# A change to a kernel

A Trainium2 kernel in raw Bass. Each change is traced through the code before it is run; then its result is given, and at the end why.

## The inputs

The reference program's inputs, by name, type and shape:

~~~text
x: float32 [1250, 512]
src: int32 [40000]
dst: int32 [40000]
edge_attr_32: float32 [40000, 32]
edge_attr_4: float32 [40000, 4]
L0_gnn_W_pre0: float32 [128, 128]
L0_gnn_b_pre0: float32 [128]
L0_gnn_W_pre1: float32 [128, 128]
L0_gnn_W_nd0: float32 [128, 128]
L0_gnn_b_nd0: float32 [128]
L0_gnn_W_nd1: float32 [128, 128]
L0_gnn_W_g1: float32 [256, 256]
L0_gnn_b_g1: float32 [256]
L0_gnn_W_g2: float32 [256, 256]
L0_gnn_b_g2: float32 [256]
L0_gnn_W_f1: float32 [32, 32]
L0_gnn_W_f2: float32 [32, 512]
L0_gnn_W_s1: float32 [384, 32]
L0_gnn_W_s2: float32 [32, 512]
L0_gnn_W_o0: float32 [128, 128]
L0_gnn_b_o0: float32 [128]
L0_gnn_W_o1: float32 [128, 128]
L0_ffn_router_w: float32 [8, 512]
L0_ffn_router_b: float32 [8]
L0_ffn_fc1_w: float32 [8, 2048, 512]
L0_ffn_fc1_b: float32 [8, 2048]
L0_ffn_fc2_w: float32 [8, 512, 1024]
L0_ffn_fc2_b: float32 [8, 512]
~~~

## The kernel

This version passes the check below. Parts that the changes do not touch are left out, as marked.

~~~python
import math
from contextlib import ExitStack
import numpy as np
import concourse.bass as bass
from concourse import mybir
F32 = mybir.dt.float32
F32R = mybir.dt.float32r
F16 = mybir.dt.float16
BF16 = mybir.dt.bfloat16
I32 = mybir.dt.int32
ALU = mybir.AluOpType
ACT = mybir.ActivationFunctionType
AXIS = mybir.AxisListType
N, D, E = 1250, 512, 40000
MUL = 128
# ... lines 16 to 18 left out
EC = E // EP
# ... lines 20 to 24 left out
ROW = 3 * MUL + 4 * MUL
# ... lines 26 to 28 left out
NEXP = 8
FF = 1024
EPS = 1e-5
TILE = 256
TILE_BITS = 8
CHUNK = 3 * D + 2
UNITS = (2 * N - NEXP) // 128 + NEXP
SMALLS = NEXP - 1
BIGS = (UNITS - SMALLS) // 2
TILES = BIGS + SMALLS
SLOTS = BIGS * TILE + SMALLS * 128
ORDER = (0, 1, 10, 2, 11, 3, 12, 4, 5, 13, 6, 14, 7, 15, 8, 9, 16)
def wait(eng, sem, value):
    if isinstance(value, int) and value <= 0:
        return
    eng.wait_ge(sem, value)
def prepare(nc, a, keep, scratch):
# ... lines 46 to 52 left out
    with ExitStack() as ctx:
        def sb(name, shape, dt=F32):
            return ctx.enter_context(nc.sbuf_tensor(name, shape, dt))
# ... lines 56 to 99 left out
        xT = sb("xT", [128, G, 4, NG])
# ... lines 101 to 140 left out
        xT_ready = sem("xT_ready")
# ... lines 142 to 173 left out
        def _(sp):
            sp.dma_start(a_int[:, :], a["src"].rearrange("(p c) -> p c", p=EP)).then_inc(a_in, 16)
            sp.dma_start(keep["x"][:, :, :], a["x"].rearrange("(g p) d -> p g d", p=NG)).then_inc(x_in, 16)
            for t in range(G):
                rows = scratch["rows"][t * NG:(t + 1) * NG, :]
                sp.wait_ge(row_pre, t + 1)
                sp.dma_start(rows[:, 0:3 * MUL], brow[t % 2][:, :]).then_inc(row_out[t % 2], 16)
                sp.wait_ge(acc_ready, t + 1)
                sp.dma_start(rows[:, 3 * MUL:ROW], keep["acc"][:, t, :]).then_inc(row_out[t % 2], 16)
            for k in range(2):
                sp.wait_ge(row_out[k], 32 * (G // 2))
# ... lines 185 to 212 left out
        def _(dve):
# ... lines 214 to 261 left out
            for t in range(G):
                dve.tensor_scalar(keep["acc"][:, t, :], keep["x"][:, t, :], mv[:, t, 0:1], rstd[:, t:t + 1],
                                  ALU.subtract, ALU.mult).then_inc(xn_ready, 1)
# ... lines 265 to 302 left out
            dve.tensor_copy(keep["w2"][:, 0, :], w2_raw[:, :]).then_inc(split_hi, 1)
            dve.wait_ge(split_hi, 1)
            link(dve.tensor_tensor(keep["w2"][:, 1, :], w2_raw[:, :], keep["w2"][:, 0, :].bitcast(F32), ALU.subtract))
            def node(t):
# ... lines 307 to 309 left out
                dve.tensor_tensor(keep["tab"][:, t, 1, :], ps_pre[t % 2][:, :, :].rearrange("p a b -> p (a b)"),
                                  keep["tab"][:, t, 0, :].bitcast(F32), ALU.subtract).then_inc(tab_done, 1)
                dve.wait_ge(g_ready, 2 * t + 2)
                wait(dve, nd_ps, t)
                dve.tensor_tensor(xgT[:, :, :], xT[:, t, 1:4, :], gT[:, 1:2, :].to_broadcast([128, 3, NG]),
                                  ALU.mult).then_inc(xg_ready, 1)
# ... lines 316 to 322 left out
        def _(act):
# ... lines 324 to 345 left out
            act.activation(std1[:, :], std[:, :], ACT.Copy, bias=1.0).then_inc(std1_done, 1)
# ... lines 347 to 361 left out
            def turned(t):
                act.wait_ge(xT_ps, t + 1)
                act.activation(xT[:, t, :, :], ps_xT[:, :, :], ACT.Copy).then_inc(xT_ready, 1)
# ... lines 365 to 374 left out
            def node(t):
# ... lines 376 to 380 left out
                for c in range(2):
                    act.activation(hT[:, c, :], ps_g1[:, c, :], ACT.Silu, bias=bg1[:, c:c + 1]).then_inc(h_ready, 1)
# ... lines 383 to 385 left out
                act.activation(keep["tab"][:, t, 0, :], pre[:, :, :].rearrange("p a b -> p (a b)"), ACT.Copy
                               ).then_inc(tab_hi, 1)
                wait(act, row_out[t % 2], 32 * (t // 2))
                act.activation(brow[t % 2][:, :], pre[:, 0:3, :].rearrange("p a b -> p (a b)"), ACT.Copy).then_inc(row_pre, 1)
# ... lines 390 to 400 left out
                act.activation(keep["acc"][:, t, :], ps_nd[:, :, :].rearrange("p a b -> p (a b)"), ACT.Copy
# ... lines 402 to 405 left out
        def _(pe):
# ... lines 407 to 422 left out
            def turned(t):
                pe.wait_ge(xn_ready, t + 1)
                wait(pe, xT_ready, t)
# ... lines 426 to 428 left out
                for m in range(3):
                    ins = pe.transpose(ps_xT[:, 1 + m, :], xn_t[:, MUL:D].rearrange("p (u m) -> p m u", m=3)[:, m, :],
# ... lines 431 to 436 left out
            def node(t):
                pe.wait_ge(xT_ready, t + 1)
                wait(pe, p0_ready, t)
                pe.matmul(ps_p0, wpre0[:, :], xT[:, t, 0, :], start=True, stop=True).then_inc(p0_ps, 1)
                pe.wait_ge(n1_ready, 1)
                wait(pe, h_ready, 2 * t)
                for c in range(2):
                    pe.matmul(ps_g1[:, c, :], wg1[:, 0, c * 128:(c + 1) * 128], xT[:, t, 0, :], start=True, stop=False)
# ... lines 445 to 447 left out
                for m in range(3):
                    pe.matmul(ps_pre[t % 2][:, m, :], xT[:, t, 1 + m, :], wpre1[:, :], start=True, stop=True)
# ... lines 450 to 474 left out
def edges(nc, a, keep, scratch):
    U, V, R = 5, 6, 10
    with ExitStack() as ctx:
        def sb(name, shape, dt=F32):
            return ctx.enter_context(nc.sbuf_tensor(name, shape, dt))
# ... lines 480 to 485 left out
        rows = [sb(f"rows{k}", [128, 2, ROW]) for k in range(V)]
        q0s = [sb(f"q0s{k}", [NG, 2, MUL], F32R) for k in range(U)]
        recT = [sb(f"recT{k}", [3 * HID, 128]) for k in range(U)]
        ohT = [sb(f"ohT{k}", [NG, 2, 128], F32R) for k in range(U)]
# ... lines 490 to 501 left out
        v3 = sb("v3", [128, 2, 3, MUL])
# ... lines 503 to 510 left out
        ps_s = ps("ps_s", [128, 2, 4 * MUL])
        ps_sum = ps("ps_sum", [NG, 4 * MUL])
        rec_landed = [sem(f"rec_landed{k}") for k in range(U)]
        rows_landed = [sem(f"rows_landed{k}") for k in range(V)]
# ... lines 515 to 521 stand in the diff
            return 0 <= s < STEPS
        def iterations(body):
            for s in range(-9, STEPS + 1):
                body(s)
# ... lines 526 to 528 left out
        def _(sp):
            def tables(s):
                k = s % U
                g = group_of(sp, s)
                wait(sp, S["hid_done"], s - U + 1)
                sp.dma_start(q0s[k][:, :, :].unsqueeze(1).bitcast(F32),
                             keep["tab"][:, bass.ds(g, 1), :, 3 * MUL:4 * MUL].bitcast(F32)).then_inc(q0_landed[k], 16)
            def body(s):
                if exists(s + 5):
# ... lines 538 to 540 left out
        def _(pool):
# ... lines 542 to 544 left out
            def records(s):
                wait(pool, S["out1_done"], 2 * (s - R + 1))
                wait(pool, S["oh_ready"], s - R + 1)
                for t in range(2):
                    pool.indirect_dma_start(
                        out=rec[s % R][:, t, 0:REC], out_offset=None, in_=a["rec"],
                        in_offset=bass.IndirectOffsetOnAxis(ap=keep["ids"][:, 2 * s + t:2 * s + t + 1], axis=0)
                    ).then_inc(rec_landed[s % U], 16)
# ... lines 553 to 574 stand in the diff
                    records(s + 9)
            for s in range(2):
                records(s)
# ... lines 578 to 585 left out
        def _(dve):
# ... lines 587 to 589 left out
                dve.memset(sign[32 * q:32 * q + 32, :], -1.0 if lo else 1.0).then_inc(S["rows_set"], 1)
            def weights(s):
                for t in range(2):
# ... lines 593 to 600 stand in the diff
                k = s % V
                dve.wait_ge(rows_landed[k], 32 * (s // V + 1))
                dve.wait_ge(S["a_ready"], s + 1)
                wait(dve, S["ip_ps"], s)
                dve.tensor_tensor(prod[:, :, :], ps_a[:, :, 0:3 * MUL], rows[k][:, :, 0:3 * MUL],
                                  ALU.mult).then_inc(S["prod_ready"], 1)
            def total(s):
                g = group_of(dve, s)
                dve.wait_ge(S["tile_summed"], 2 * s + 2)
                wait(dve, S["acc_done"], s)
                acc_g = keep["acc"][:, bass.ds(g, 1), :]
                dve.tensor_tensor(acc_g, ps_sum[:, :].unsqueeze(1), acc_g, ALU.add).then_inc(S["acc_done"], 1)
            def split(s):
                dve.wait_ge(S["zc_ready"], s + 1)
                wait(dve, S["s_ps"], 2 * s)
                dve.scalar_tensor_tensor(z[:, :, :].rearrange("p a b -> p (a b)"), ssp[:, :], is_lo[:, :],
                                         zc[:, :].bitcast(F32), ALU.mult, ALU.add).then_inc(S["z_ready"], 1)
# ... lines 618 to 630 left out
            def scalars(s):
                k = s % V
                dve.wait_ge(S["w_ready"], 2 * s + 2)
                wv = w[:, :, :].rearrange("p t (a b u) -> p t a b u", a=2, b=2)[:, :, :, 0, :]
                x0 = rows[k][:, :, 3 * MUL:4 * MUL].unsqueeze(2).to_broadcast([128, 2, 2, MUL])
                wait(dve, S["tile_summed"], 2 * s)
                u = feat[:, :, :].rearrange("p t (b u) -> p t b u", b=5)[:, :, 0:5:4, :]
                dve.tensor_tensor(u, wv, x0, ALU.mult).then_inc(S["u_ready"], 1)
            def halves(s):
                dve.wait_ge(S["prod_ready"], s + 1)
# ... lines 641 to 660 stand in the diff
                                                   rec[c][:, t, SH + 1 + m:SH + 2 + m], v3[:, t, m, :], ALU.mult, ALU.add)
                ins.then_inc(S["out1_done"], 1)
            def body(s):
                if exists(s + 1):
                    split(s + 1)
                if exists(s):
                    weights(s)
                if exists(s + 3):
# ... lines 669 to 686 stand in the diff
        def _(act):
            act.preload_act_table_set("natural_log_exp_and_others")
            act.wait_ge(S["rows_set"], 8)
# ... lines 690 to 698 left out
            def rounded(s):
                act.wait_ge(S["ssp_ready"], s + 1)
                wait(act, S["z_ready"], s)
                act.activation(zc[:, :], ssp[:, :], ACT.Copy, scale=sign[:, :]).then_inc(S["zc_ready"], 1)
            def filters(s, t):
                c = s % R
                n = 2 * s + t
                wait(act, S["w_ready"], n - 1)
                act.wait_ge(S["f_ps"], n + 1)
                act.activation(fs[:, t, 0:2 * MUL], ps_f[:, 0:2 * MUL], ACT.Copy,
                               scale=rec[c][:, t, SH:SH + 1]).then_inc(S["fs_ready"], 1)
                act.activation(fs[:, t, 2 * MUL:4 * MUL], ps_f[:, 2 * MUL:4 * MUL], ACT.Copy).then_inc(S["fs_ready"], 1)
            def terms(s, t):
                k, c = s % V, s % R
                act.wait_ge(rows_landed[k], 32 * (s // V + 1))
                wait(act, S["dot2_ready"], s - 1)
                for m in range(3):
                    act.activation(term[s % 2][:, m, t, :], rows[k][:, t, (4 + m) * MUL:(5 + m) * MUL], ACT.Copy,
                                   scale=rec[c][:, t, SH + 1 + m:SH + 2 + m]).then_inc(S["term_ready"], 1)
            def inner(s):
                act.wait_ge(S["ip_ps"], s + 1)
                wait(act, S["hid_done"], s)
                act.activation(ipT[:, :, :], ps_hi[:, 2:4, :], ACT.Copy, scale=1.0 / 3.0).then_inc(S["ip_ready"], 1)
            def transposed(s):
                k = s % U
                act.wait_ge(S["tr_done"], s + 1)
                wait(act, S["hid_done"], s - U + 1)
                act.activation(ohT[k][:, :, :], ps_tr[0:NG, 1:3, :], ACT.Copy).then_inc(S["ohT_ready"], 1)
                act.activation(recT[k][:, :], ps_tr[0:3 * HID, 0, :], ACT.Copy).then_inc(S["recT_ready"], 1)
            def onehots(s):
                c = s % R
                act.wait_ge(rec_landed[s % U], 32 * (s // U + 1))
# ... lines 731 to 736 left out
                wait(act, S["tile_summed"], 2 * (s - R + 1))
                act.activation(oh[c][:, :, :], off[:, :, :], ACT.Relu, scale=-1.0, bias=1.0).then_inc(S["oh_ready"], 1)
            def body(s):
                if exists(s + 1):
                    filters(s + 1, 0)
                if exists(s + 5):
                    transposed(s + 5)
                if exists(s + 2):
                    rounded(s + 2)
                if exists(s + 3):
                    inner(s + 3)
                if exists(s + 1):
                    filters(s + 1, 1)
                    terms(s + 1, 0)
                if exists(s + 3):
                    softplus(s + 3)
                if exists(s + 1):
                    terms(s + 1, 1)
                if exists(s + 7):
# ... lines 756 to 758 left out
        def _(pe):
            def transposes(s):
                c = s % R
                pe.wait_ge(rec_landed[s % U], 32 * (s // U + 1))
# ... lines 763 to 768 left out
            def receivers(s, g):
                k = s % U
                pe.wait_ge(S["ohT_ready"], s + 1)
                wait(pe, S["prod_ready"], s)
                for t in range(2):
                    for h in range(2):
                        ins = pe.matmul(ps_a[:, t, 0:3 * MUL].unsqueeze(1).unsqueeze(1), ohT[k][:, t, :],
                                        keep["tab"][:, bass.ds(g, 1), h:h + 1, 0:3 * MUL], start=(h == 0), stop=(h == 1))
                ins.then_inc(S["a_ready"], 1)
# ... lines 778 to 785 left out
            def hidden(s):
                k = s % U
                ps_hid = ps_hi[:, 0:2, :].rearrange("p a b -> p (a b)")
                pe.wait_ge(S["recT_ready"], s + 1)
                pe.wait_ge(q0_landed[k], 16 * (s // U + 1))
# ... lines 791 to 799 left out
            def filters(s, t):
# ... lines 801 to 803 left out
                wait(pe, S["w_ready"], n - 1)
                for h in range(2):
                    f = pe.matmul(ps_f[:, :], z[0:64, t, :], keep["w2"][0:64, h, :], start=(h == 0), stop=(h == 1))
                    if h == 1:
                        f.then_inc(S["f_ps"], 1)
                    ins = pe.matmul(ps_s[:, t, :], z[64:128, t, :], keep["w2"][64:128, h, :], start=(h == 0), stop=(h == 1))
                ins.then_inc(S["s_ps"], 1)
            def sums(s, t):
                c = s % R
                if t == 0:
                    wait(pe, S["acc_done"], s)
                    pe.wait_ge(S["w4_ready"], s + 1)
                pe.wait_ge(S["out1_done"], 2 * s + t + 1)
                pe.matmul(ps_sum[:, :], oh[c][:, t, :], feat[:, t, 0:4 * MUL], start=(t == 0), stop=False)
                pe.matmul(ps_sum[:, 0:MUL], oh[c][:, t, :], w4[:, t, :], start=False, stop=(t == 1)
                          ).then_inc(S["tile_summed"], 1)
            def body(s):
                if exists(s - 1):
                    sums(s - 1, 1)
                if exists(s + 1):
                    filters(s + 1, 0)
                if exists(s + 4):
                    g = group_of(pe, s + 4)
                if exists(s + 5):
                    transposes(s + 5)
                if exists(s + 4):
                    receivers(s + 4, g)
                if exists(s + 3):
                    inner(s + 3)
                if exists(s + 1):
# ... lines 834 to 841 left out
        def sb(name, shape, dt=F32):
            return ctx.enter_context(nc.sbuf_tensor(name, shape, dt))
# ... lines 844 to 848 left out
def route(nc, a, keep, scratch, plan):
    with ExitStack() as ctx:
        def sb(name, shape, dt=F32):
            return ctx.enter_context(nc.sbuf_tensor(name, shape, dt))
# ... lines 853 to 898 left out
        S = {n: ctx.enter_context(nc.semaphore(n)) for n in names.split()}
        block = ctx.enter_context(nc.Block())
        def has(t):
            return not isinstance(t, int) or t < G
# ... lines 903 to 911 left out
        def _(sp):
            for dst, src in ((wo0[:, :], a["L0_gnn_W_o0"]), (wo1[:, :], a["L0_gnn_W_o1"]),
# ... lines 914 to 916 left out
                sp.dma_start(dst, src).then_inc(S["params_in"], 16)
            sp.wait_ge(S["zeros_set2"], 1)
            slots = scratch["x_slots"].rearrange("(k p f) d -> k p (f d)", p=128, f=3)
            for i in range(SLOTS // 384):
                sp.dma_start(slots[i], zero_slots[:, :]).then_inc(S["filled2"], 16)
# ... lines 922 to 947 left out
        def _(dve):
# ... lines 949 to 981 left out
            def normed(t, k):
                wait(dve, S["x3T_ps"], t - 1)
                wait(dve, S["x3_done"], t - 1)
                dve.tensor_scalar(x3s[k][:, :].unsqueeze(1), keep["x"][:, bass.ds(t, 1), :], mean[:, bass.ds(t, 1)],
                                  rstd[:, bass.ds(t, 1)], ALU.subtract, ALU.mult).then_inc(S["x3s_ready"], 1)
            def router(t, k):
                dve.wait_ge(S["x3s_ready"], t + 1)
                dve.tensor_scalar(x3[:, bass.ds(t, 1), :], x3s[k][:, :].unsqueeze(1), 1.0, None, ALU.mult
                                  ).then_inc(S["x3_done"], 1)
                if has(t + 2):
                    normed(t + 2, k)
                dve.wait_ge(S["l_ps"], t + 1)
                dve.tensor_scalar(logit[:, bass.ds(t, 1), :], ps_l[k][:, :].unsqueeze(1), 1.0, None, ALU.mult
# ... lines 995 to 1002 left out
            dve.tensor_tensor(gap[:, 0, :], top[:, :, 1], top[:, :, 0], ALU.subtract).then_inc(S["gap_ready"], 1)
# ... lines 1004 to 1019 left out
            link(dve.tensor_tensor(plan["weight"][:, 1, :], gap[:, 1, :], plan["weight"][:, 0, :], ALU.mult))
# ... lines 1021 to 1028 left out
            link(dve.tensor_tensor(small[:, 5:7, :], small[:, 3:5, :], small[:, 1:3, :], ALU.subtract))
            dve.scalar_tensor_tensor(small[:, 7, :], ps_cnt[:, 0, :], -1.0, small[:, 5, :], ALU.add, ALU.add)
            dve.scalar_tensor_tensor(small[:, 8, :], ps_cnt[:, 0, :], -1.0, small[:, 1, :], ALU.mult, ALU.add)
            link(dve.tensor_tensor(small[:, 0, :], small[:, 3, :], small[:, 6, :], ALU.add))
            def by_expert(k):
                return small[:, k, :].unsqueeze(2).to_broadcast([NG, NEXP, 2 * G])
            dve.tensor_scalar(small[:, 0, :], small[:, 0, :], -1.0, float(SLOTS - 128), ALU.mult, ALU.add)
            link(dve.tensor_tensor(odd[:, :, :], rank[:, :, :], by_expert(8), ALU.is_gt))
            dve.tensor_tensor(odd[:, :, :], odd[:, :, :], by_expert(0), ALU.mult)
            link(dve.tensor_tensor(rank[:, :, :], rank[:, :, :], by_expert(7), ALU.add))
            link(dve.tensor_tensor(rank[:, :, :], rank[:, :, :], odd[:, :, :], ALU.add))
            link(dve.tensor_tensor(rank[:, :, :], rank[:, :, :], hit[:, :, :], ALU.mult))
# ... lines 1041 to 1045 left out
            def reached(rows, k, n):
                return (rows.unsqueeze(2).to_broadcast([1, n, NEXP - 1]),
                        small[0:1, k, 1:NEXP].unsqueeze(1).to_broadcast([1, n, NEXP - 1]), ALU.is_ge)
            dve.tensor_tensor(reach[:, :, :], *reached(big_row[:, 0:TILES], 5, TILES))
            dve.tensor_tensor(reach_odd[:, :, :], *reached(odd_row[:, :], 6, SMALLS))
            link(dve.tensor_scalar(by_odd[:, 1, :], odd_row[:, :], small[0:1, 4, NEXP - 1:NEXP], None, ALU.is_lt))
            dve.tensor_reduce(by_pair[:, :], reach[:, :, :], AXIS.X, ALU.add)
            link(dve.tensor_reduce(by_odd[:, 0, :], reach_odd[:, :, :], AXIS.X, ALU.add))
            link(dve.tensor_tensor(by_odd[:, 2, :], by_odd[:, 0, :], by_pair[:, BIGS:TILES], ALU.subtract))
            link(dve.tensor_tensor(by_odd[:, 3, :], by_odd[:, 2, :], by_odd[:, 1, :], ALU.mult))
            link(dve.tensor_tensor(by_pair[:, BIGS:TILES], by_pair[:, BIGS:TILES], by_odd[:, 3, :], ALU.add))
            link(dve.tensor_copy(plan["tile_expert"][:, :], by_pair[:, :]))
        @block.scalar
        def _(act):
            def linear(t, k):
                act.wait_ge(S["accT_ps"], t + 1)
                wait(act, S["o_ps"], t - 1)
                act.activation(accT[k][:, :, :], ps_T[k][:, :, :], ACT.Copy).then_inc(S["accT_ready"], 1)
# ... lines 1064 to 1067 left out
            def router(t, k):
                act.wait_ge(S["x3T_ps"], t + 1)
                wait(act, S["l_ps"], t - 1)
                act.activation(x3Ts[k][:, :, :], ps_T[k][:, :, :], ACT.Copy).then_inc(S["x3T_ready"], 1)
# ... lines 1072 to 1075 left out
        def _(pe):
# ... lines 1077 to 1082 left out
            def linear(t, k):
                if has(t + 1):
# ... lines 1085 to 1102 left out
            def router(t, k):
                if has(t + 1):
# ... lines 1105 to 1116 left out
            pe.matmul(ps_cnt[:, 1, :], onesq[:, :], small[:, 0, :], start=True, stop=True).then_inc(S["prefixed2"], 1)
def experts(nc, a, keep, scratch, plan, out):
    FC = FF // 128
    U = 2
# ... lines 1121 to 1130 stand in the diff
        def ps(name, shape, dt=F32):
            return ctx.enter_context(nc.psum_tensor(name, shape, dt))
        def sem(name):
            return ctx.enter_context(nc.semaphore(name))
        raw = [sb(f"raw{i}", [128, CHUNK]) for i in range(FC)]
        w1 = [sb(f"w1_{i}", [128, 2, 2 * D], F32R) for i in range(4)]
# ... lines 1137 to 1142 stand in the diff
        is_lo = sb("is_lo3", [2, 1])
        sign = sb("sign3", [2, 1])
        ones_f = sb("ones_f3", [2, 128])
# ... lines 1146 to 1152 stand in the diff
        ps_h = [ps(f"ps_h{i}", [128, 2, TILE]) for i in range(4)]
# ... lines 1154 to 1160 stand in the diff
        yg_in = [sem(f"yg_in{i}") for i in range(YG)]
        stored = sem("stored")
# ... lines 1163 to 1172 stand in the diff
                e = sp.value_load(plan["tile_expert"][0:1, ORDER[s]:ORDER[s] + 1], min_val=0, max_val=NEXP - 1)
                wait(sp, S["xT_ps"], UNIT[s])
# ... lines 1175 to 1181 stand in the diff
                load(s, s % U)
            for t in range(G):
                sp.wait_ge(S["x4_done"], t + 1)
                sp.dma_start(out[t * NG:(t + 1) * NG, :], keep["x"][:, t, :]).then_inc(stored, 16)
            sp.wait_ge(stored, 16 * G)
        @block.gpsimd
        def _(pool):
            pool.wait_ge(y_out, 16 * TILES)
            for t in range(G):
                if t >= YG:
                    pool.wait_ge(S["x4_done"], t - YG + 1)
                for i in range(2):
                    pool.indirect_dma_start(
                        out=yg[t % YG][:, i, :], out_offset=None, in_=scratch["y_slots"],
                        in_offset=bass.IndirectOffsetOnAxis(ap=plan["slot"][:, i, t:t + 1], axis=0)
                    ).then_inc(yg_in[t % YG], 16)
        @block.scalar
# ... lines 1199 to 1243 stand in the diff
            act.activation(ones2[:, :], ones_f[:, :], ACT.Copy).then_inc(S["ones_ready"], 1)
            tokens(0, 0)
            for f in range(LAG):
                w1_hi(0, f)
                w2_hi(0, f)
            for s in range(TILES):
                body(s, s % U)
            results(TILES - 1)
            act.wait_ge(y_out, 16 * TILES)
        @block.vector
        def _(dve):
            dve.memset(is_lo[:, :], 1.0).then_inc(S["set3"], 1)
            dve.memset(sign[:, :], -1.0).then_inc(S["set3"], 1)
            dve.memset(ones_f[:, :], 1.0).then_inc(S["set3"], 1)
            dve.wait_ge(S["set3"], 3)
            dve.memset(is_lo[0:1, :], 0.0).then_inc(S["set3"], 1)
            dve.memset(sign[0:1, :], 1.0).then_inc(S["set3"], 1)
# ... lines 1261 to 1267 stand in the diff
                    dve.wait_ge(S["w2_hi"], n + 1)
# ... lines 1269 to 1299 stand in the diff
            tokens(0, 0)
            for f in range(LAG):
                w_lo(0, f)
            for s in range(TILES):
                body(s, s % U)
            for t in range(G):
                dve.wait_ge(yg_in[t % YG], 32 * (t // YG + 1))
                x_t = keep["x"][:, t, :]
                dve.scalar_tensor_tensor(x_t, yg[t % YG][:, 0, :], plan["weight"][:, 0, t:t + 1], x_t,
                                         ALU.mult, ALU.add).then_inc(S["x4_first"], 1)
                dve.wait_ge(S["x4_first"], t + 1)
                dve.scalar_tensor_tensor(x_t, yg[t % YG][:, 1, :], plan["weight"][:, 1, t:t + 1], x_t,
                                         ALU.mult, ALU.add).then_inc(S["x4_done"], 1)
        @block.tensor
# ... lines 1314 to 1348 stand in the diff
                if f == 0:
# ... lines 1350 to 1368 stand in the diff
            transposes(0)
# ... lines 1370 to 1376 stand in the diff
def program(nc, a, out):
    with ExitStack() as ctx:
        keep = {}
        def sb(name, shape, dt=F32):
            keep[name] = ctx.enter_context(nc.sbuf_tensor(name, shape, dt))
        scratch = {"x_slots": nc.dram_tensor("x_slots", (SLOTS, D), F32, kind="Internal").ap(),
                   "y_slots": nc.dram_tensor("y_slots", (SLOTS, D), F32, kind="Internal").ap(),
                   "rows": nc.dram_tensor("node_rows", (N, ROW), F32, kind="Internal").ap()}
        sb("x", [NG, G, D])
        sb("acc", [NG, G, D])
        sb("ident", [128, 128])
        sb("half", [128, 1])
        with ExitStack() as gnn:
# ... lines 1390 to 1396 left out
            sb("w2", [128, 2, 4 * MUL], F32R)
# ... lines 1398 to 1401 left out
def kernel(**inputs):
# ... lines 1403 to 1407 left out
    at = (c // (EC // 2) << 15) + (MARK0 + c % (EC // 2) << 7) + p
    rec = np.zeros((1 << 16, REC), np.float32)
    rec[:, A_ID] = -1.0
    rec[at, A_ID] = i["src"].astype(np.float32)
    rec[at, B_ID] = i["dst"].astype(np.int32).view(np.float32)
    rec[at, SH:SH + 4] = i["edge_attr_4"]
    rec[at, ATTR:ATTR + 32] = i["edge_attr_32"]
# ... lines 1415 to 1422 left out
    w1 = i["L0_ffn_fc1_w"].reshape(NEXP, 2, fc, 128, 4, 128).transpose(0, 2, 5, 4, 1, 3).reshape(NEXP, fc, 128, 2 * D)
    w2 = i["L0_ffn_fc2_w"].reshape(NEXP, D, fc, 128).transpose(0, 2, 3, 1)
    b1 = i["L0_ffn_fc1_b"].reshape(NEXP, 2, fc, 128).transpose(0, 2, 3, 1)
    i["wc"] = np.ascontiguousarray(np.concatenate([w1, w2, b1], axis=-1))
    i["b2"] = np.ascontiguousarray(np.stack([i["L0_ffn_fc2_b"]] * 2, axis=1))
# ... lines 1428 to 1430 left out
    out = nc.dram_tensor("out_x", (N, D), F32, kind="ExternalOutput").ap()
    program(nc, a, out)
    return _run(nc, [arrays], core_ids=[0]).results[0]["out_x"]
~~~

## The check

Each version is built for the chip and then run in the instruction-level simulator with its race detector on. The run must end, and the outputs must be finite and agree with the reference within bounds. A version can fail by a data race, a semaphore race, a deadlock, NaN or inf, wrong values, a read of memory that it has not written, or a refusal by the build. The simulator fills memory that was never written with NaN and refuses most reads of bytes that still belong to an earlier tile.

## Change 1, to the kernel above

~~~diff
--- before.py
+++ after.py
@@ -515,7 +515,7 @@
         q0_landed = [sem(f"q0_landed{k}") for k in range(U)]
         names = ("pad_set rows_set off_ready oh_ready tr_done recT_ready ohT_ready a_ready prod_ready pair_ready ip_ps "
                  "ip_ready hid_done abs_ready exp_ready ln_ready ssp_ready zc_ready z_ready f_ps s_ps fs_ready w_ready term_ready dot1_ready dot2_ready "
-                 "u_ready v3_ready v3_second w4_ready out1_done tile_summed acc_done")
+                 "u_ready v3_ready w4_ready out1_done tile_summed acc_done")
         S = {n: sem(n) for n in names.split()}
         block = ctx.enter_context(nc.Block())
         def exists(s):
@@ -553,22 +553,23 @@
             def gather(s):
                 k = s % V
                 pool.wait_ge(rec_landed[s % U], 32 * (s // U + 1))
-                wait(pool, S["v3_second"], s - V + 1)
+                wait(pool, S["u_ready"], s - V + 1)
                 wait(pool, S["term_ready"], 6 * (s - V + 1))
                 for t in range(2):
                     pool.indirect_dma_start(
                         out=rows[k][:, t, :], out_offset=None, in_=scratch["rows"],
                         in_offset=bass.IndirectOffsetOnAxis(ap=rec[s % R][:, t, B_ID:B_ID + 1].bitcast(I32), axis=0)
                     ).then_inc(rows_landed[k], 16)
-            def vectors(s):
+            def vectors(s, t):
                 k = s % V
-                pool.wait_ge(S["w_ready"], 2 * s + 1)
-                wait(pool, S["out1_done"], 2 * s - 1)
-                pool.tensor_tensor(v3[:, 0, :, :], rows[k][:, 0, 4 * MUL:ROW].rearrange("p (m u) -> p m u", m=3),
-                                   w[:, 0, MUL:2 * MUL].unsqueeze(1).to_broadcast([128, 3, MUL]),
+                pool.wait_ge(S["w_ready"], 2 * s + t + 1)
+                wait(pool, S["out1_done"], 2 * s + t - 1)
+                pool.tensor_tensor(v3[:, t, :, :], rows[k][:, t, 4 * MUL:ROW].rearrange("p (m u) -> p m u", m=3),
+                                   w[:, t, MUL:2 * MUL].unsqueeze(1).to_broadcast([128, 3, MUL]),
                                    ALU.mult).then_inc(S["v3_ready"], 1)
             def body(s):
-                vectors(s)
+                vectors(s, 0)
+                vectors(s, 1)
                 if exists(s + 5):
                     gather(s + 5)
                 if exists(s + 9):
@@ -593,8 +594,8 @@
                     n = 2 * s + t
                     dve.wait_ge(S["fs_ready"], 2 * n + 2)
                     dve.wait_ge(S["s_ps"], n + 1)
+                    wait(dve, S["v3_ready"], n - 1)
                     if t == 0:
-                        wait(dve, S["v3_ready"], s)
                         wait(dve, S["w4_ready"], s)
                     dve.tensor_tensor(w[:, t, :], ps_s[:, t, :], fs[:, t, :], ALU.mult).then_inc(S["w_ready"], 1)
             def products(s):
@@ -641,20 +642,13 @@
                 wait(dve, S["ip_ps"], s)
                 dve.tensor_tensor(pair[:, :, :], prod[:, :, 0:MUL], prod[:, :, MUL:2 * MUL],
                                   ALU.add).then_inc(S["pair_ready"], 1)
-            def second_vectors(s):
-                k = s % V
-                dve.tensor_tensor(v3[:, 1, :, :], rows[k][:, 1, 4 * MUL:ROW].rearrange("p (m u) -> p m u", m=3),
-                                  w[:, 1, MUL:2 * MUL].unsqueeze(1).to_broadcast([128, 3, MUL]),
-                                  ALU.mult).then_inc(S["v3_second"], 1)
             def fourth(s):
                 dve.wait_ge(S["dot2_ready"], s + 1)
                 dve.tensor_tensor(w4[:, :, :], dot[:, 1, :, :], w[:, :, 3 * MUL:4 * MUL], ALU.mult).then_inc(S["w4_ready"], 1)
             def outputs(s, t):
                 c = s % R
-                if t == 1:
-                    dve.wait_ge(S["v3_second"], s + 1)
+                dve.wait_ge(S["v3_ready"], 2 * s + t + 1)
                 if t == 0:
-                    dve.wait_ge(S["v3_ready"], s + 1)
                     dve.wait_ge(S["u_ready"], s + 1)
                 for m in range(3):
                     ins = dve.scalar_tensor_tensor(feat[:, t, (1 + m) * MUL:(2 + m) * MUL], feat[:, t, 4 * MUL:5 * MUL],
@@ -669,18 +663,16 @@
                     products(s + 3)
                 if exists(s - 1):
                     total(s - 1)
+                if exists(s + 3):
+                    halves(s + 3)
                 if exists(s + 2):
                     softplus(s + 2)
                 if exists(s):
                     dot1(s)
-                if exists(s + 3):
-                    halves(s + 3)
-                if exists(s):
+                    scalars(s)
                     dot2(s)
-                    scalars(s)
-                    second_vectors(s)
+                    outputs(s, 0)
                     fourth(s)
-                    outputs(s, 0)
                     outputs(s, 1)
             iterations(body)
         @block.scalar
@@ -1121,10 +1113,12 @@
     LAG = 2
     YG = G // 2
     HI, LO = 0, 1
-    SIZE = [2 if k < BIGS else 1 for k in ORDER]
+    LARGE = [k < BIGS for k in ORDER]
+    SIZE = [2 if large else 1 for large in LARGE]
     START = [k * TILE if k < BIGS else BIGS * TILE + (k - BIGS) * 128 for k in ORDER]
     UNIT = [sum(SIZE[:s]) for s in range(TILES + 1)]
-    ONES = [SIZE[:s].count(1) * FC for s in range(TILES + 1)]
+    LARGES = [sum(LARGE[:s]) for s in range(TILES + 1)]
+    LITTLE = [s - LARGES[s] for s in range(TILES + 1)]
     with ExitStack() as ctx:
         def sb(name, shape, dt=F32):
             return ctx.enter_context(nc.sbuf_tensor(name, shape, dt))
@@ -1137,6 +1131,8 @@
         w2 = [sb(f"w2_{i}", [128, 2, D], F32R) for i in range(FC)]
         xs = sb("xs_tile", [128, 2, D])
         xT = [sb(f"xT_{i}", [128, 2, 4, TILE], F32R) for i in range(U)]
+        x32 = [sb(f"x32_{i}", [128, 4, 128]) for i in range(U)]
+        a32 = [sb(f"a32_{i}", [128, 128]) for i in range(4)]
         b2_in = [sb(f"b2_in{i}", [2, D]) for i in range(U)]
         b2c = sb("b2c", [2, D], F32R)
         b2 = [sb(f"b2_{i}", [2, D], F32R) for i in range(U)]
@@ -1146,7 +1142,6 @@
         ones2 = sb("ones2", [2, 128], F32R)
         gate = sb("gate", [128, 2, TILE])
         act_f = sb("act_f", [128, 2, TILE])
-        both = [sb(f"both{i}", [128, 2, 128]) for i in range(2)]
         act_a = [sb(f"act_a{i}", [128, 2, TILE], F32R) for i in range(4)]
         y = sb("y", [128, 2, D])
         yg = [keep["acc"][:, 2 * i:2 * i + 2, :] for i in range(YG)]
@@ -1154,7 +1149,7 @@
         ps_y = [ps(f"ps_y{i}", [128, D]) for i in range(2)]
         ps_x = [ps(f"ps_x{i}", [128, 4, 128]) for i in range(2)]
         names = ("set3 ones_ready xT_ps xT_hi xT_ready b2c_ready b2_ready w1_hi w1_ready w2_hi w2_ready gate_ready h_ps "
-                 "both_ready a_ready a_hi a_split y_ps y_ready x4_first x4_done xs_in")
+                 "x32_ready chunk_done a_ready a_hi a_split y_ps y_ready x4_first x4_done xs_in")
         S = {n: sem(n) for n in names.split()}
         raw_in = [sem(f"raw_in{i}") for i in range(FC)]
         y_out = sem("y_out")
@@ -1163,10 +1158,13 @@
         block = ctx.enter_context(nc.Block())
         def has(s):
             return 0 <= s < TILES
+        def split(s):
+            return has(s) and LARGE[s]
         def rows_of(table, s):
             return table[START[s]:START[s] + 128 * SIZE[s], :].rearrange("(j p) d -> p j d", p=128)
         def chunk(s, f):
-            return s + f // FC, f % FC, s * FC + f
+            s, f = s + f // FC, f % FC
+            return s, f, LARGES[s] * FC + f
         @block.sync
         def _(sp):
             def load(s, k):
@@ -1175,7 +1173,10 @@
                 sp.dma_start(xs[:, 0:SIZE[s], :], rows_of(scratch["x_slots"], s)).then_inc(S["xs_in"], 16)
                 sp.dma_start(b2_in[k][:, :], a["b2"][bass.ds(e, 1)].rearrange("e p d -> p (e d)")).then_inc(S["xs_in"], 16)
                 for f in range(FC):
-                    wait(sp, S["a_ready"], s * FC + f - FC + 1)
+                    if split(s - 1):
+                        sp.wait_ge(S["a_ready"], (s - 1) * FC + f + 1)
+                    elif has(s - 1):
+                        sp.wait_ge(S["chunk_done"], LITTLE[s - 1] * FC + f + 1)
                     sp.dma_start(raw[f][:, :], a["wc"][bass.ds(e, 1), f:f + 1].rearrange("e f p w -> p (e f w)")
                                  ).then_inc(raw_in[f], 16)
             for s in range(TILES):
@@ -1199,45 +1200,48 @@
         def _(act):
             def w1_hi(s, f):
                 s, f, _ = chunk(s, f)
-                if has(s):
+                if split(s):
                     act.wait_ge(raw_in[f], 16 * s + 16)
                     act.activation(w1[f % 4][:, HI, :], raw[f][:, 0:2 * D], ACT.Copy).then_inc(S["w1_hi"], 1)
             def w2_hi(s, f):
                 s, f, _ = chunk(s, f)
-                if has(s):
+                if split(s):
                     act.activation(w2[f][:, HI, :], raw[f][:, 2 * D:3 * D], ACT.Copy).then_inc(S["w2_hi"], 1)
             def tokens(s, k):
                 for j in range(SIZE[s]):
                     act.wait_ge(S["xT_ps"], UNIT[s] + j + 1)
-                    act.activation(xT[k][:, HI, :, j * 128:(j + 1) * 128], ps_x[j][:, :, :], ACT.Copy).then_inc(S["xT_hi"], 1)
+                    if LARGE[s]:
+                        act.activation(xT[LARGES[s] % U][:, HI, :, j * 128:(j + 1) * 128], ps_x[j][:, :, :], ACT.Copy
+                                       ).then_inc(S["xT_hi"], 1)
+                    else:
+                        act.activation(x32[LITTLE[s] % U][:, :, :], ps_x[j][:, :, :], ACT.Copy).then_inc(S["x32_ready"], 1)
                 wait(act, S["b2_ready"], s)
                 act.wait_ge(S["xs_in"], 32 * s + 32)
                 act.activation(b2c[:, :], b2_in[k][:, :], ACT.Copy, scale=sign[:, :]).then_inc(S["b2c_ready"], 1)
             def results(s):
                 wait(act, y_out, 16 * s)
                 for j in range(SIZE[s]):
-                    act.wait_ge(S["y_ps"], UNIT[s] + j + 1)
+                    if LARGE[s]:
+                        act.wait_ge(S["y_ps"], 2 * LARGES[s] + j + 1)
+                    else:
+                        act.wait_ge(S["chunk_done"], LITTLE[s + 1] * FC)
                     act.activation(y[:, j, :], ps_y[j][:, :], ACT.Copy).then_inc(S["y_ready"], 1)
                 act.wait_ge(S["y_ready"], UNIT[s + 1])
                 act.dma_start(rows_of(scratch["y_slots"], s), y[:, 0:SIZE[s], :]).then_inc(y_out, 16)
             def body(s, k):
                 for f in range(FC):
                     n = s * FC + f
+                    act.wait_ge(S["h_ps"], n + 1)
                     t = 128 * SIZE[s]
-                    if SIZE[s] == 2:
-                        act.wait_ge(S["h_ps"], n + 1)
-                        h1 = ps_h[f % 4][:, 0, :]
-                    else:
-                        act.wait_ge(S["both_ready"], ONES[s] + f + 1)
-                        h1 = both[f % 2][:, 0, :]
-                    act.activation(gate[:, f % 2, 0:t], h1, ACT.Silu,
+                    act.activation(gate[:, f % 2, 0:t], ps_h[f % 4][:, 0, 0:t], ACT.Silu,
                                    bias=raw[f][:, 3 * D:3 * D + 1]).then_inc(S["gate_ready"], 1)
                     w1_hi(s, f + LAG)
-                    act.wait_ge(S["a_ready"], n + 1)
-                    act.activation(act_a[f % 4][:, HI, 0:t], act_f[:, f % 2, 0:t], ACT.Copy).then_inc(S["a_hi"], 1)
-                    w2_hi(s, f + LAG)
+                    if LARGE[s]:
+                        act.wait_ge(S["a_ready"], n + 1)
+                        act.activation(act_a[f % 4][:, HI, :], act_f[:, f % 2, :], ACT.Copy).then_inc(S["a_hi"], 1)
                     if f == LAG - 1 and has(s - 1):
                         results(s - 1)
+                    w2_hi(s, f + LAG)
                     if f == 5 and has(s + 1):
                         tokens(s + 1, (k + 1) % U)
             act.wait_ge(S["set3"], 5)
@@ -1261,7 +1265,7 @@
             dve.wait_ge(S["set3"], 5)
             def w_lo(s, f):
                 s, f, n = chunk(s, f)
-                if has(s):
+                if split(s):
                     dve.wait_ge(S["w1_hi"], n + 1)
                     dve.tensor_tensor(w1[f % 4][:, LO, :], raw[f][:, 0:2 * D], w1[f % 4][:, HI, :].bitcast(F32),
                                       ALU.subtract).then_inc(S["w1_ready"], 1)
@@ -1269,31 +1273,27 @@
                     dve.tensor_tensor(w2[f][:, LO, :], raw[f][:, 2 * D:3 * D], w2[f][:, HI, :].bitcast(F32),
                                       ALU.subtract).then_inc(S["w2_ready"], 1)
             def tokens(s, k):
-                for j in range(SIZE[s]):
-                    dve.wait_ge(S["xT_hi"], UNIT[s] + j + 1)
+                for j in range(2 if LARGE[s] else 0):
+                    dve.wait_ge(S["xT_hi"], 2 * LARGES[s] + j + 1)
                     at = slice(j * 128, (j + 1) * 128)
-                    dve.tensor_tensor(xT[k][:, LO, :, at], ps_x[j][:, :, :], xT[k][:, HI, :, at].bitcast(F32),
+                    x = xT[LARGES[s] % U]
+                    dve.tensor_tensor(x[:, LO, :, at], ps_x[j][:, :, :], x[:, HI, :, at].bitcast(F32),
                                       ALU.subtract).then_inc(S["xT_ready"], 1)
                 dve.wait_ge(S["b2c_ready"], s + 1)
                 dve.scalar_tensor_tensor(b2[k][:, :], b2_in[k][:, :], is_lo[:, :], b2c[:, :].bitcast(F32),
                                          ALU.mult, ALU.add).then_inc(S["b2_ready"], 1)
-            def add_halves(s, f):
-                dve.wait_ge(S["h_ps"], s * FC + f + 1)
-                dve.tensor_reduce(both[f % 2][:, :, :], ps_h[f % 4][:, :, :].rearrange("p h (i t) -> p h t i", i=2),
-                                  AXIS.X, ALU.add).then_inc(S["both_ready"], 1)
             def body(s, k):
                 for f in range(FC):
                     n = s * FC + f
+                    dve.wait_ge(S["gate_ready"], n + 1)
                     t = 128 * SIZE[s]
-                    if SIZE[s] == 1:
-                        add_halves(s, f)
-                    dve.wait_ge(S["gate_ready"], n + 1)
-                    h2 = ps_h[f % 4][:, 1, :] if SIZE[s] == 2 else both[f % 2][:, 1, :]
-                    dve.scalar_tensor_tensor(act_f[:, f % 2, 0:t], h2, raw[f][:, 3 * D + 1:3 * D + 2],
+                    product = act_f[:, f % 2, :] if LARGE[s] else a32[f % 4][:, :]
+                    dve.scalar_tensor_tensor(product, ps_h[f % 4][:, 1, 0:t], raw[f][:, 3 * D + 1:3 * D + 2],
                                              gate[:, f % 2, 0:t], ALU.add, ALU.mult).then_inc(S["a_ready"], 1)
-                    dve.wait_ge(S["a_hi"], n + 1)
-                    dve.tensor_tensor(act_a[f % 4][:, LO, 0:t], act_f[:, f % 2, 0:t],
-                                      act_a[f % 4][:, HI, 0:t].bitcast(F32), ALU.subtract).then_inc(S["a_split"], 1)
+                    if LARGE[s]:
+                        dve.wait_ge(S["a_hi"], LARGES[s] * FC + f + 1)
+                        dve.tensor_tensor(act_a[f % 4][:, LO, :], act_f[:, f % 2, :],
+                                          act_a[f % 4][:, HI, :].bitcast(F32), ALU.subtract).then_inc(S["a_split"], 1)
                     w_lo(s, f + LAG)
                     if f == 5 and has(s + 1):
                         tokens(s + 1, (k + 1) % U)
@@ -1314,35 +1314,33 @@
         def _(pe):
             def transposes(s):
                 pe.wait_ge(S["xs_in"], 32 * s + 32)
-                wait(pe, S["xT_ready"], UNIT[s])
+                wait(pe, S["xT_ready"], 2 * LARGES[s])
+                wait(pe, S["x32_ready"], LITTLE[s])
                 for j in range(SIZE[s]):
                     for c in range(4):
                         ins = pe.transpose(ps_x[j][:, c, :], xs[:, j, c * 128:(c + 1) * 128], keep["ident"][:, :])
                     ins.then_inc(S["xT_ps"], 1)
             def up(s, k, f):
                 n = s * FC + f
-                if f == 0:
-                    pe.wait_ge(S["xT_ready"], UNIT[s + 1])
-                pe.wait_ge(S["w1_ready"], n + 1)
+                if LARGE[s]:
+                    pe.wait_ge(S["xT_ready"], 2 * LARGES[s] + 2)
+                    pe.wait_ge(S["w1_ready"], LARGES[s] * FC + f + 1)
+                else:
+                    pe.wait_ge(S["x32_ready"], LITTLE[s] + 1)
+                    pe.wait_ge(raw_in[f], 16 * s + 16)
                 wait(pe, S["a_ready"], n - 3)
                 for h in range(2):
                     for c in range(4):
-                        at = (2 * c + h) * 128
-                        if SIZE[s] == 2:
+                        at = slice((2 * c + h) * 128, (2 * c + h + 1) * 128)
+                        if LARGE[s]:
                             for i, x in ((HI, HI), (HI, LO), (LO, HI)):
-                                ins = pe.matmul(ps_h[f % 4][:, h, :], w1[f % 4][:, i, at:at + 128], xT[k][:, x, c, :],
+                                ins = pe.matmul(ps_h[f % 4][:, h, :], w1[f % 4][:, i, at], xT[LARGES[s] % U][:, x, c, :],
                                                 start=(c == 0 and i == x), stop=(c == 3 and i == LO))
                         else:
-                            for i in (HI, LO) if c < 3 else (LO, HI):
-                                if i == HI:
-                                    ins = pe.matmul(ps_h[f % 4][:, h, :].rearrange("p (i t) -> p i t", i=2),
-                                                    w1[f % 4][:, HI, at:at + 128], xT[k][:, :, c, 0:128],
-                                                    start=(c == 0), stop=(c == 3))
-                                else:
-                                    ins = pe.matmul(ps_h[f % 4][:, h, 128:256], w1[f % 4][:, LO, at:at + 128],
-                                                    xT[k][:, HI, c, 0:128], start=False, stop=False)
+                            ins = pe.matmul(ps_h[f % 4][:, h, 0:128], raw[f][:, at], x32[LITTLE[s] % U][:, c, :],
+                                            start=(c == 0), stop=(c == 3))
                 ins.then_inc(S["h_ps"], 1)
-            def down(s, k, f):
+            def down(s, f):
                 s, f, n = chunk(s, f)
                 if not has(s):
                     return
@@ -1350,19 +1348,25 @@
                     wait(pe, S["y_ready"], UNIT[s])
                     pe.wait_ge(S["b2_ready"], s + 1)
                     for j in range(SIZE[s]):
-                        pe.matmul(ps_y[j][:, :], ones2[:, :], b2[k][:, :], start=True, stop=False)
-                pe.wait_ge(S["w2_ready"], n + 1)
-                pe.wait_ge(S["a_split"], n + 1)
-                for j in range(SIZE[s]):
-                    for i, v in ((HI, HI), (HI, LO), (LO, HI)):
-                        ins = pe.matmul(ps_y[j][:, :], act_a[f % 4][:, i, j * 128:(j + 1) * 128], w2[f][:, v, :],
-                                        start=False, stop=(f == FC - 1 and i == LO))
-                    if f == FC - 1:
-                        ins.then_inc(S["y_ps"], 1)
+                        pe.matmul(ps_y[j][:, :], ones2[:, :], b2[s % U][:, :], start=True, stop=False)
+                last = f == FC - 1
+                if LARGE[s]:
+                    pe.wait_ge(S["w2_ready"], n + 1)
+                    pe.wait_ge(S["a_split"], n + 1)
+                    for j in range(2):
+                        for i, v in ((HI, HI), (HI, LO), (LO, HI)):
+                            ins = pe.matmul(ps_y[j][:, :], act_a[f % 4][:, i, j * 128:(j + 1) * 128], w2[f][:, v, :],
+                                            start=False, stop=(last and i == LO))
+                        if last:
+                            ins.then_inc(S["y_ps"], 1)
+                else:
+                    pe.wait_ge(S["a_ready"], s * FC + f + 1)
+                    pe.matmul(ps_y[0][:, :], a32[f % 4][:, :], raw[f][:, 2 * D:3 * D],
+                              start=False, stop=last).then_inc(S["chunk_done"], 1)
             def body(s, k):
                 for f in range(FC):
                     up(s, k, f)
-                    down(s, k if f >= LAG else (k + 1) % U, f - LAG)
+                    down(s, f - LAG)
                     if f == 4 and has(s + 1):
                         transposes(s + 1)
             pe.wait_ge(S["ones_ready"], 1)
@@ -1370,7 +1374,7 @@
             for s in range(TILES):
                 body(s, s % U)
             for f in range(LAG):
-                down(TILES, (TILES - 1) % U, f - LAG)
+                down(TILES, f - LAG)
 _INS = ["x", "src", "rec", "L0_gnn_W_pre0", "L0_gnn_b_pre0", "L0_gnn_W_pre1", "L0_gnn_W_nd0", "L0_gnn_b_nd0",
         "L0_gnn_W_nd1", "L0_gnn_W_g1", "bg1", "L0_gnn_W_g2", "bg2", "L0_gnn_W_f1", "wf2",
         "L0_gnn_W_s1", "ws2", "L0_gnn_W_o0", "L0_gnn_b_o0", "L0_gnn_W_o1", "rw", "L0_ffn_router_b", "wc", "b2"]
~~~

### Trace

1. Hunks, in order.
- Semaphore list: `v3_second` goes.
- Pool `gather`: waits on `u_ready` instead. `vectors(s, t)` makes both halves of `v3`.
- DVE `weights`: waits `v3_ready` at `n - 1` for each t.
- DVE `second_vectors` goes; `outputs` waits `v3_ready` per t; `halves`, `scalars` and `outputs(s, 0)` move earlier.
- `experts` tables: `LARGES` and `LITTLE` replace `ONES`.
- Buffers: `x32` and `a32` come, `both` goes.
- Semaphores: `x32_ready` and `chunk_done` come, `both_ready` goes.
- `chunk` counts large tiles only; `load` waits on `a_ready` or `chunk_done`.
- ACT: splits only large tiles; in `body` the `a_ready` wait falls under `if LARGE[s]`.
- DVE: small products go to `a32`; `add_halves` goes.
- PE: small tiles use fp32 matmuls on `raw`, `x32` and `a32`.

2. Does `gather` overwrite `rows[k]` too early? `gather(s+5)` in Pool body s reuses the slot of step s-1 (V = 6). It waits `u_ready >= s`, so `scalars(s-1)` is done; `products(s-1)` was observed earlier on DVE through `prod_ready`. `term_ready >= 6*s` covers ACT. Pool's own reads: `vectors(s, 1)` waits `out1_done >= 2s`, and `outputs(s-1, 1)` waited `v3_ready >= 2s`, both products of s-1. At s=0 the value is 0; at s=1, `gather(6)` needs `u_ready >= 1`. Ordered.

3. `v3` and `w`. `vectors(s, t)` waits `out1_done >= 2s+t-1`, the reader `outputs(s-1, t)`. `weights(s)` waits `v3_ready >= 2s+t-1`, the Pool reader of `w[:, t]` in step s-1; `w4_ready >= s` covers `fourth(s-1)`, and `u_ready` was observed in `outputs(s-1, 0)`. The loads of `rows` are covered because `products(s)` waited `rows_landed` on DVE three bodies before `w_ready` for s rises. These waits hold.

4. Does the new DVE order make a cycle? `halves(s+3)` needs `prod_ready >= s+4`, from `products(s+3)` just before it, and `ip_ps >= s+3`, which `products` already awaited. `outputs(s, 0)` needs `v3_ready >= 2s+1`; Pool needs `w_ready` and outputs of s-1 only. `feat` is protected by `tile_summed >= 2s` in `scalars`, ahead of both `outputs` and `fourth`. No cycle.

5. Tables. UNITS = 2492 // 128 + 8 = 27, SMALLS = 7, BIGS = 10, TILES = 17, FC = 8. Small tiles stand at s = 2, 4, 6, 9, 11, 13, 16. `LARGES` has 18 entries, so `chunk(16, 8)` indexes 17 safely, and `chunk(0, -2)` yields s = -1, which `has` rejects.

6. Space, in bytes per partition. `raw` 8*6152 = 49216; `w1` 32768; `w2` 32768; `xs` 4096; `xT` 16384; `x32` 4096; `a32` 2048; `b2_in`, `b2c` and `b2` 10240; the two ones tensors 1024; `gate` and `act_f` 4096; `act_a` 8192; `y` 4096. That is 169024. `x` and `acc` add 40960 (G = 10), `ident` 512: about 210500 plus the small scalars and the plan tensors. The Trainium skill's SBUF page gives about 208 KiB usable, 212992. About 2.4 KB remain for those, so no refusal shows from the printed lines.

7. PE operands. Small `up` has fp32 `raw[f][:, at]` and `x32`, both fp32, 128 columns into `ps_h[f % 4][:, h, 0:128]`. The h=1 group starts after h=0 has finished, so clearing the bank's bits harms nothing. Small `down` adds 512 fp32 columns onto the bias matmul that started `ps_y`. Writers come first: `x32_ready`, `raw_in` and `a_ready` are awaited. These are legal and initialised.

8. Counts. `w1_hi`, `a_hi`, `w1_ready`, `w2_ready` and `a_split` rise only for large chunks, and their waits use `LARGES[s] * FC + f + 1`. `y_ps` uses `2 * LARGES[s] + j + 1`; the last `results(16)` waits `chunk_done >= 56`, which is 7*8. `load` for a tile after a small one waits for that chunk's `chunk_done`, so PE's reads of `raw` are over. These agree.

9. `a32[f % 4]`: is it rewritten while PE reads it? DVE waits `gate_ready >= n+1`, ACT had waited `h_ps >= n+1`, and `up(n)` stands behind `down(n-3)`, hence behind `down(n-4)`. The TensorE page states that MATMULs complete in program order. Closed.

10. `gate[:, f % 2]` has two slots. ACT writes it with Silu at chunk n; DVE reads it in the product of chunk n. The write at n needs the DVE read at n-2 finished, i.e. `a_ready >= n-1`. Formerly every ACT chunk executed `act.wait_ge(S["a_ready"], n + 1)`, which gave this. Now it sits under `if LARGE[s]`. Does something else close it in a small tile?

11. First small tile, s = 2, chunks 16 to 23. ACT at f=0: `h_ps >= 17`, Silu into `gate[:, 0]`, no wait on DVE. At f=1: `h_ps >= 18`, Silu into `gate[:, 1]`, then `results(1)`, which waits `y_out`, `y_ps` and `y_ready`; `y_ps` there comes from `down(1, 7)`, needing `a_split` of chunk 15 only. `w1_hi(2, 2)` and `w2_hi(2, 3)` do nothing. At f=2: `h_ps >= 19`, then Silu overwrites `gate[:, 0]`, still possibly being read by DVE for chunk 16.

12. Can `h_ps >= 19` imply DVE finished chunk 16, `a_ready >= 17`? `up(18)` waits `a_ready >= n - 3 = 15`, `x32_ready >= 1` and `raw_in[2]`. Ahead of it on PE is `down(1, 7)`, chunk 15. `down(2, 0)`, which waits `a_ready >= 17`, comes after `up(18)`. So no. A middle trip, f=5, n=21: `up(21)` follows `down(2, 2)`, giving `a_ready >= 19`, but chunk 19's read needs 20. One short again. The write of `gate` is unordered with DVE's read.

13. Remaining: ACT's read of `act_f` at f-2 is over, since DVE itself waited `a_hi` for f-2. `ps_h` reuse is covered by `a_ready >= n-3`. `ps_x` is covered by `xT_ready` and `x32_ready`. No cycle shows: PE's `down(s, 0)` needs `results(s-1)`, which ACT runs at f=1.

14. The unordered pair on `gate` exists in every small tile whatever the timing, because no semaphore chain joins DVE's read to ACT's write two chunks later. Values may come out right when DVE is quick, but the detector should report the pair. The forecast is a data race in SBUF.

Verdict before the run: it fails with a data race (chance of passing: 6 in 100).

### Result

The version failed with a data race.

~~~text
RaceCondition: Single-core race (core 0)
WRITE(gate) without proper synchronization with prior op READ(gate) which is DVE instruction #3579, but this WRITE is only synchronized with DVE instructions through #3578.
Prior Instruction I-42842 : DVE TensorScalarPtr wait:S[gate_ready]>=17 out=[dt.float32@a32_0_set:[[128, 128], [1, 128]]] in=[dt.float32@ps_h0_set+256:[[512, 128], [1, 128]], dt.float32@raw0_set+1537:[[1538, 128], [1, 1]], dt.float32@gate_set:[[512, 128], [1, 128]]] op0=AluOpType.add reverse0=False op1=AluOpType.mult reverse1=False apply_transpose=False is_tensor_scalar_addr=False is_scalar_tensor_tensor=True is_tensor_tensor_scan=False negate_second_output=False  update:S[a_ready]++1
Current Instruction I-41957 : ACT Activation wait:S[h_ps]>=19 out=[dt.float32@gate_set:[[512, 128], [1, 128]]] in=[dt.float32@ps_h2_set:[[512, 128], [1, 128]], dt.float32@raw2_set+1536:[[1538, 128], [1, 1]], 1, 0] func=ActivationFunctionType.Silu  update:S[gate_ready]++1
~~~

## Trying a fix

Steps 10 to 12 found it. The WRITE waiting `h_ps` >= 19 is Silu of chunk 18; the READ, DVE #3579 waiting `gate_ready` >= 17, is chunk 16's product. Synchronization reaches only #3578. ACT can await `a_ready` >= n - 1 before the Silu in both tile kinds.

~~~diff
--- before.py
+++ after.py
@@ -1234,4 +1234,5 @@
                     act.wait_ge(S["h_ps"], n + 1)
                     t = 128 * SIZE[s]
+                    wait(act, S["a_ready"], n - 1)
                     act.activation(gate[:, f % 2, 0:t], ps_h[f % 4][:, 0, 0:t], ACT.Silu,
                                    bias=raw[f][:, 3 * D:3 * D + 1]).then_inc(S["gate_ready"], 1)
~~~

`a_ready` rises once per chunk in both tile kinds, so n - 1 counts the product of chunk n-2, the last reader of the slot. That product needs only `gate_ready` >= n - 1 and splits or tokens which ACT issued by chunk n-3, so no cycle arises. No space is added. A second fault later in the experts could still have been hidden, but the reuse of `raw`, `a32`, `ps_h` and `x32` counts out, which favours a pass. Chance of passing: 91 in 100.

The patched version passed the check.

The pass confirms that the added wait orders every rewrite of `gate`, and that nothing behind it fails the check; the patched version was not run on a chip. The patch cures the fault. For large tiles it asks nothing new. In small tiles ACT can no longer write a slot before DVE has read it. Raising `wait(pe, S["a_ready"], n - 3)` in `up` to `n - 1` would also order the pair, but it would put the wait on matmuls that do not touch `gate`.

## Why change 1 failed

The deciding rule comes from the code: a buffer with two slots, `gate[:, f % 2, 0:t]`, may be rewritten for chunk n only after its reader has finished chunk n-2. Before the change, `act.wait_ge(S["a_ready"], n + 1)` in each ACT chunk gave that and more.

A chip could meet the same race: the Trainium skill's architecture overview calls unsynced concurrent access a real hazard between engines that run in parallel. This version was not run on a chip, so no wrong values were seen there.

The trace in hindsight. The forecast was right, by the true cause. Steps 10 to 12 decided it and hold when recounted. Step 6 takes G = 10 from a left-out line and leaves small tensors unsummed; the run reached the race detector, so the build did not refuse this version. Steps 2 to 5, 7 to 9 and 13 found no second fault, and the patched version, which adds one line, passed the check.

To carry over. When a change makes a cross-engine wait conditional, list each buffer whose reuse that wait also ordered, and recompute on the skipped path the semaphore value each rewrite needs against what the remaining chain gives.
